# A change to a kernel

A Trainium2 kernel in Tile for eight cores. Each change is traced through the code before it is run; then its result is given, and at the end why.

## The reference

~~~python
import numpy as np
import jax
import jax.numpy as jnp
def _softmax(x, axis=-1):
    return jax.nn.softmax(x, axis=axis)
def _gelu(x):
    return jax.nn.gelu(x, approximate=True)
def _silu(x):
    return jax.nn.silu(x)
def _sigmoid(x):
    return jax.nn.sigmoid(x)
def _layernorm(x, axis=-1, eps=1e-05):
    m = jnp.mean(x, axis=axis, keepdims=True)
    v = jnp.var(x, axis=axis, keepdims=True)
    return (x - m) / jnp.sqrt(v + eps)
def _scatter_add(tgt, idx, src, axis=0):
    return tgt.at[idx].add(src)
def _segment_sum(src, seg, n):
    return jax.ops.segment_sum(src, seg, n)
kernel_name = 'mk_prb_d1_jaxref_r8_0e9f28'
def setup_float32(seed: int=0):
    np.random.seed(seed)
    _w = jnp.asarray
    def _L0_attn_setup():
        import jax, jax.numpy as jnp
        import numpy as np
        N_EMBD = 128
        N_HEAD = 16
        HEAD_DIM = N_EMBD // N_HEAD
        LATENT_DIM = N_EMBD // 2
        B, T = (4, 256)
        key = jax.random.key(0)
        ks = jax.random.split(key, 5)
        def init(k, fan_in, fan_out):
            bound = 1.0 / np.sqrt(fan_in)
            return jax.random.uniform(k, (fan_in, fan_out), jnp.float32, -bound, bound)
        return {'x': jax.random.normal(ks[0], (B, T, N_EMBD), jnp.float32), 'Wc_down': init(ks[1], N_EMBD, LATENT_DIM), 'Wq_up': init(ks[2], LATENT_DIM, N_EMBD), 'Wkv_up': init(ks[3], LATENT_DIM, 2 * HEAD_DIM), 'Wc_proj': init(ks[4], N_EMBD, N_EMBD)}
    _L0_attn_in = _L0_attn_setup()
    def _L0_ffn_setup():
        import jax, jax.numpy as jnp
        import numpy as np
        B, S, D = (2, 256, 128)
        E, K, DFF = (8, 2, 4 * 128)
        EPS_GATE = 1e-08
        EPS_LN = 1e-05
        key = jax.random.key(0)
        ks = jax.random.split(key, 4)
        scaled = lambda k, shape, fan: jax.random.normal(k, shape, jnp.float32) / np.sqrt(fan).astype(np.float32)
        return {'x': jax.random.normal(ks[0], (B, S, D), jnp.float32), 'Wg': scaled(ks[1], (D, E), D), 'bg': jnp.zeros((E,), jnp.float32), 'W1': scaled(ks[2], (E, D, DFF), D), 'b1': jnp.zeros((E, DFF), jnp.float32), 'W2': scaled(ks[3], (E, DFF, D), DFF), 'b2': jnp.zeros((E, D), jnp.float32), 'gamma': jnp.ones((D,), jnp.float32), 'beta': jnp.zeros((D,), jnp.float32)}
    _L0_ffn_in = _L0_ffn_setup()
    _d = {'L0_attn_x': _L0_attn_in['x'], 'L0_attn_Wc_down': _L0_attn_in['Wc_down'], 'L0_attn_Wq_up': _L0_attn_in['Wq_up'], 'L0_attn_Wkv_up': _L0_attn_in['Wkv_up'], 'L0_attn_Wc_proj': _L0_attn_in['Wc_proj'], 'L0_ffn_Wg': _L0_ffn_in['Wg'], 'L0_ffn_bg': _L0_ffn_in['bg'], 'L0_ffn_W1': _L0_ffn_in['W1'], 'L0_ffn_b1': _L0_ffn_in['b1'], 'L0_ffn_W2': _L0_ffn_in['W2'], 'L0_ffn_b2': _L0_ffn_in['b2'], 'L0_ffn_gamma': _L0_ffn_in['gamma'], 'L0_ffn_beta': _L0_ffn_in['beta']}
    _x0 = _d['L0_attn_x']
    _d['L0_attn_x'] = jax.random.normal(jax.random.fold_in(jax.random.key(0), 1), (16, 512, 128), dtype=_x0.dtype)
    del _x0
    return _d
def reference_float32(L0_attn_x, L0_attn_Wc_down, L0_attn_Wq_up, L0_attn_Wkv_up, L0_attn_Wc_proj, L0_ffn_Wg, L0_ffn_bg, L0_ffn_W1, L0_ffn_b1, L0_ffn_W2, L0_ffn_b2, L0_ffn_gamma, L0_ffn_beta):
    def _L0_attn_ref(x, Wc_down, Wq_up, Wkv_up, Wc_proj):
        import jax, jax.numpy as jnp
        import numpy as np
        N_EMBD = 128
        N_HEAD = 16
        HEAD_DIM = N_EMBD // N_HEAD
        LATENT_DIM = N_EMBD // 2
        B, T = (4, 256)
        Bsz, Tlen, C = x.shape
        latent = x @ Wc_down
        q = (latent @ Wq_up).reshape(Bsz, Tlen, N_HEAD, HEAD_DIM)
        kv = latent @ Wkv_up
        k, v = (kv[..., :HEAD_DIM], kv[..., HEAD_DIM:])
        scale = 1.0 / np.sqrt(HEAD_DIM)
        att = jnp.einsum('bthd,bsd->bhts', q, k) * scale
        causal = jnp.tril(jnp.ones((Tlen, Tlen), dtype=bool))
        att = jnp.where(causal[None, None], att, -jnp.inf)
        att = jax.nn.softmax(att, axis=-1)
        y = jnp.einsum('bhts,bsd->bthd', att, v).reshape(Bsz, Tlen, C)
        return y @ Wc_proj
    def _L0_ffn_ref(x, Wg, bg, W1, b1, W2, b2, gamma, beta):
        import jax, jax.numpy as jnp
        import numpy as np
        B, S, D = (2, 256, 128)
        E, K, DFF = (8, 2, 4 * 128)
        EPS_GATE = 1e-08
        EPS_LN = 1e-05
        b, s, d = x.shape
        xf = x.reshape(-1, d)
        T = xf.shape[0]
        num_experts = Wg.shape[1]
        logits = xf @ Wg + bg
        w = jax.nn.softmax(logits, axis=-1)
        top_w, top_idx = jax.lax.top_k(w, K)
        top_w = top_w / (top_w.sum(axis=-1, keepdims=True) + EPS_GATE)
        cw = jnp.zeros((T, num_experts), xf.dtype).at[jnp.arange(T)[:, None], top_idx].add(top_w)
        out = jnp.zeros_like(xf)
        for e in range(num_experts):
            h = jax.nn.gelu(xf @ W1[e] + b1[e], approximate=False)
            y = h @ W2[e] + b2[e]
            out = out + cw[:, e:e + 1] * y
        mu = out.mean(axis=-1, keepdims=True)
        var = out.var(axis=-1, keepdims=True)
        out = (out - mu) / jnp.sqrt(var + EPS_LN) * gamma + beta
        return out.reshape(b, s, d)
    x = L0_attn_x
    xn = _layernorm(x, axis=-1)
    x = x + _L0_attn_ref(xn, L0_attn_Wc_down, L0_attn_Wq_up, L0_attn_Wkv_up, L0_attn_Wc_proj) + _L0_ffn_ref(xn, L0_ffn_Wg, L0_ffn_bg, L0_ffn_W1, L0_ffn_b1, L0_ffn_W2, L0_ffn_b2, L0_ffn_gamma, L0_ffn_beta)
    return x
_drawn_inputs = setup_float32
def setup_float32(seed=0):
    import zlib
    import numpy as np
    out = dict(_drawn_inputs(seed))
    spreads = {'L0_ffn_bg': (0.0, 0.435),
     'L0_ffn_b1': (0.0, 0.8),
     'L0_ffn_b2': (0.0, 0.605),
     'L0_ffn_gamma': (1.0, 0.6),
     'L0_ffn_beta': (0.0, 0.8)}
    factors = {'L0_attn_Wc_down': 3.915,
     'L0_attn_Wq_up': 8.0,
     'L0_attn_Wkv_up': 3.992,
     'L0_attn_Wc_proj': 3.981}
    for name, (base, spread) in spreads.items():
        noise = np.random.default_rng([zlib.crc32(name.encode()), seed]).standard_normal(out[name].shape)
        drawn = base * np.exp(spread * noise) if base else spread * noise
        out[name] = jnp.asarray(drawn.astype(out[name].dtype))
    for name, factor in factors.items():
        out[name] = (out[name] * factor).astype(out[name].dtype)
    return out
def setup_inputs():
    return {k: jnp.asarray(v).astype(jnp.bfloat16) for k, v in setup_float32(0).items()}
def reference(**inputs):
    out = reference_float32(**{k: v.astype(jnp.float32) for k, v in inputs.items()})
    return jax.tree.map(lambda v: v.astype(jnp.bfloat16), out)
~~~

## The kernel

This version passes the check below. Lines that stand in the diff are not repeated here, as marked.

~~~python
import numpy as np
import ml_dtypes
import concourse.bass as bass
import concourse.tile as tile
from concourse import mybir
F32 = mybir.dt.float32
BF = mybir.dt.bfloat16
F16 = mybir.dt.float16
ACTF = mybir.ActivationFunctionType
ALU = mybir.AluOpType
AX = mybir.AxisListType
NB = 2
NT = 4
NTB = NB * NT
# ... lines 15 to 68 stand in the diff
        nc.sync.dma_start(out=bgb[:], in_=ins["L0_ffn_bg"].rearrange("(o e) -> o e", o=1).broadcast_to([128, 8]))
        w1 = wp.tile([128, NE, 512], BF, name="w1")
        nc.sync.dma_start(out=w1[:], in_=ins["L0_ffn_W1"].rearrange("e c f -> c e f"))
        w2 = wp.tile([128, NE, 4, 128], BF, name="w2")
        nc.scalar.dma_start(out=w2[:], in_=ins["L0_ffn_W2"].rearrange("e (k p) c -> p e k c", p=128))
        b1r = wp.tile([32, 128], BF, name="b1r")
        nc.sync.dma_start(out=b1r[:], in_=ins["L0_ffn_b1"].rearrange("e (k p) -> (e k) p", p=128))
        b2 = wp.tile([8, 128], BF, name="b2")
        nc.sync.dma_start(out=b2[:], in_=ins["L0_ffn_b2"][:, :])
        wpj = wp.tile([128, 128], BF, name="wpj")
        nc.sync.dma_start(out=wpj[:], in_=ins["L0_attn_Wc_proj"][:, :])
        gam = wp.tile([128, 128], BF, name="gam")
# ... lines 81 to 87 stand in the diff
        wkrep = wp.tile([64, 16, 8], BF, name="wkrep")
        nc.gpsimd.tensor_copy(out=wkrep[:], in_=wkv[:, None, 0:8].broadcast_to([64, 16, 8]))
        def rstd_of(var_ap, n, tag):
# ... lines 91 to 97 stand in the diff
        for b in range(NB):
            st = kp.tile([128, 4, 6], F32, tag="st")
            mv = kp.tile([128, 4, 2], F32, tag="mv")
            for i in range(4):
                nc.vector.bn_stats(out=st[:, i, :], in_=x_sb[:, 4 * b + i, :])
            for i in range(4):
                nc.vector.bn_aggr(out=mv[:, i, :], in_=st[:, i, :])
            rs = rstd_of(mv[:, :, 1], 4, "x")
# ... lines 106 to 137 stand in the diff
        lg = ap.tile([128, NTB, 8], F32, name="lg")
        nc.vector.tensor_tensor(out=lg[:], in0=gp[:], in1=bgb[:, None, :].broadcast_to([128, NTB, 8]), op=ALU.add)
        mx8 = ap.tile([128, NTB, 8], F32, name="mx8")
        ix8 = ap.tile([128, NTB, 8], mybir.dt.uint32, name="ix8")
        for t in range(NTB):
            nc.vector.max_with_indices(out_max=mx8[:, t, :], out_indices=ix8[:, t, :], in_=lg[:, t, :])
        ixf = ap.tile([128, NTB, 2], F32, name="ixf")
        nc.vector.tensor_copy(out=ixf[:], in_=ix8[:, :, 0:2])
        pe8 = ap.tile([128, NTB, 8], F32, name="pe8")
        nc.vector.tensor_tensor(out=pe8[:], in0=mx8[:], in1=mx8[:, :, 0:1].broadcast_to([128, NTB, 8]), op=ALU.subtract)
        nc.scalar.activation(out=pe8[:], in_=pe8[:], func=ACTF.Exp)
        sm = ap.tile([128, NTB], F32, name="sm")
        nc.vector.tensor_reduce(out=sm[:], in_=pe8[:], axis=AX.X, op=ALU.add)
        rsm = ap.tile([128, NTB], F32, name="rsm")
        nc.vector.reciprocal(out=rsm[:], in_=sm[:])
        w12 = ap.tile([128, NTB, 2], F32, name="w12")
        nc.vector.tensor_tensor(out=w12[:], in0=pe8[:, :, 0:2], in1=rsm[:, :, None].broadcast_to([128, NTB, 2]), op=ALU.mult)
        den = ap.tile([128, NTB], F32, name="den")
        nc.vector.tensor_reduce(out=den[:], in_=w12[:], axis=AX.X, op=ALU.add)
        nc.vector.tensor_scalar(out=den[:], in0=den[:], scalar1=1e-8, scalar2=None, op0=ALU.add)
        nc.vector.reciprocal(out=den[:], in_=den[:])
# ... lines 159 to 165 stand in the diff
        nc.vector.tensor_tensor(out=oh[:], in0=oh[:], in1=w12[:, :, 1:2].broadcast_to([128, NTB, 8]), op=ALU.mult)
# ... lines 167 to 288 stand in the diff
            cc.remote_dma_broadcast_einops(every[:], osb[:].rearrange("p a b -> p (a b)"), remote_sem=recv, repeat="R p f -> S p R f")
            cc.wait_inc(recv, 16, acquire=[every[:]])
        nc.sync.dma_start(out=out.rearrange("(r b) (i p) c -> p r (b i) c", r=8, p=128),
                          in_=every[:].rearrange("p r (g c) -> p r g c", g=NTB))
~~~

## The check

Each version is built for the chip and then run in the instruction-level simulator with its race detector on. The run must end, and the outputs must be finite and agree with the reference within bounds. A version can fail by a data race, a semaphore race, a deadlock, NaN or inf, wrong values, a read of memory that it has not written, or a refusal by the build. The simulator fills memory that was never written with NaN and refuses most reads of bytes that still belong to an earlier tile. Tile gives a tile its slot at its first write; tiles of one tag take their slots in the order in which the code first writes them, while other ready work may be reordered; a deadlock over slots is found when the kernel is built.

## Change 1, to the kernel above

~~~diff
--- before.py
+++ after.py
@@ -15,54 +15,73 @@
 NE = 8
 def input_shard_spec():
     return {"L0_attn_x": (("core_a", "core_b", "hbm"), None, None)}
+BIG = 59904.0
 def _consts(nc):
     ident = np.eye(128, dtype=np.float16)
     p = np.arange(128)
-    sel = np.zeros((128, 4, 128), np.float32)
-    for i in range(4):
-        sel[p % 32 == i, i, :] = -1.0
-    e = np.zeros((128, 4, 128), np.float32)
-    mk = np.zeros((128, 4, 128), np.float32)
-    mk2 = np.zeros((128, 4, 128), np.float32)
-    s = np.arange(128)
+    r = np.arange(32)
+    em = np.zeros((128, 4, 128), np.float32)
     for a in range(4):
-        e[p, a, 32 * a + p % 32] = 1.0
-        mk2[:, a, :] = np.where(s[None, :] < (32 * a + p % 32)[:, None], -1e30, 0.0)
-        mk[:, a, :] = np.where(s[None, :] > (32 * a + p % 32)[:, None], -1e30, 0.0)
-    big = np.concatenate([sel.reshape(128, -1), e.reshape(128, -1), mk.reshape(128, -1), mk2.reshape(128, -1)], 1)
+        em[p, a, 32 * a + p % 32] = 1.0
+    tri1 = np.where(r[None, :] > (p % 32)[:, None], -1e30, 0.0)
+    tri2 = np.where(r[None, :] < (p % 32)[:, None], -1e30, 0.0)
+    big = np.concatenate([em.reshape(128, -1), tri1, tri2], 1)
     pm = np.zeros((128, 16), np.float32)
-    for i in range(4):
+    for i in range(3):
         pm[(p // 8) % 4 == i, i] = 1.0
-    pm[:, 4:12] = np.arange(8)[None, :]
-    pm[:, 12] = -0.5
-    return (nc.inline_tensor(ident, name="c_ident"),
+        pm[p % 32 == 24 + i, 3 + i] = -1.0
+    pm[:, 6:14] = np.arange(8)[None, :]
+    pm[:, 14] = -0.5
+    t = np.arange(128)
+    dm = np.zeros((128, 128), np.float16)
+    ind = np.zeros((4, 512), np.float16)
+    wx = np.zeros((4, 2, 128), np.float32)
+    for a in range(4):
+        dm[p % 32 == 28 + a, :] = np.where(t // 32 > a, -BIG, 0.0)[None, :]
+        ind[a] = np.tile(t // 32 == a, 4)
+        wx[a, :, p % 32 == 28 + a] = BIG
+    ih = np.concatenate([ident, dm], 1)
+    return (nc.inline_tensor(ih, name="c_ih"),
             nc.inline_tensor(big.astype(ml_dtypes.bfloat16), name="c_big"),
-            nc.inline_tensor(pm, name="c_pm"))
+            nc.inline_tensor(pm, name="c_pm"),
+            nc.inline_tensor(ind, name="c_ind"),
+            nc.inline_tensor(wx.astype(ml_dtypes.bfloat16).reshape(4, 256), name="c_wx"))
 def kernel(tc, ins, outs):
     nc = tc.nc
     out = outs[0]
-    d_ident, d_big, d_pm = _consts(nc)
+    d_ih, d_big, d_pm, d_ind, d_wx = _consts(nc)
     x_d = ins["L0_attn_x"]
     with tc.sbuf_pool(name="w", bufs=1) as wp, tc.sbuf_pool(name="act", bufs=1) as ap, \
             tc.sbuf_pool(name="work", bufs=3) as kp, tc.sbuf_pool(name="pp", bufs=2) as pp, \
             tc.psum_pool(name="ps", bufs=1) as ps:
         x_sb = ap.tile([128, NTB, 128], BF, name="x_sb")
         xv = x_d.rearrange("b (i p) c -> p (b i) c", p=128)
-        nc.sync.dma_start(out=x_sb[:, 0:4, :], in_=xv[:, 0:4, :])
-        nc.scalar.dma_start(out=x_sb[:, 4:8, :], in_=xv[:, 4:8, :])
+        for h in range(4):
+            (nc.sync if h % 2 == 0 else nc.scalar).dma_start(out=x_sb[:, 2 * h:2 * h + 2, :], in_=xv[:, 2 * h:2 * h + 2, :])
         pm = wp.tile([128, 16], F32, name="pm")
         nc.sync.dma_start(out=pm[:], in_=d_pm[:, :])
-        ident = wp.tile([128, 128], F16, name="ident")
-        nc.scalar.dma_start(out=ident[:], in_=d_ident[:, :])
+        cih = wp.tile([128, 2, 128], F16, name="cih")
+        nc.scalar.dma_start(out=cih[:], in_=d_ih[:, :].rearrange("p (a b) -> p a b", a=2))
+        ident, dm = cih[:, 0], cih[:, 1]
         wc = wp.tile([128, 64], BF, name="wc")
         nc.sync.dma_start(out=wc[:], in_=ins["L0_attn_Wc_down"][:, :])
         wq = wp.tile([64, 128], BF, name="wq")
         nc.scalar.dma_start(out=wq[:], in_=ins["L0_attn_Wq_up"][:, :])
         wkv = wp.tile([64, 16], BF, name="wkv")
         nc.sync.dma_start(out=wkv[:], in_=ins["L0_attn_Wkv_up"][:, :])
-        cbig = wp.tile([128, 4, 4, 128], BF, name="cbig")
-        nc.scalar.dma_start(out=cbig[:], in_=d_big[:, :].rearrange("p (a b c) -> p a b c", a=4, b=4))
-        sel, em, mk, mk2 = cbig[:, 0], cbig[:, 1], cbig[:, 2], cbig[:, 3]
+        latT = ap.tile([68, NB, 512], F16, name="latT")
+        wqx = wp.tile([68, 2, 4, 32], BF, name="wqx")
+        nc.gpsimd.memset(wqx[0:64], 0.0)
+        for b in range(NB):
+            nc.scalar.dma_start(out=latT[64:68, b, :], in_=d_ind[:, :])
+        nc.scalar.dma_start(out=wqx[64:68], in_=d_wx[:, :].rearrange("p (x j r) -> p x j r", x=2, j=4))
+        cbig = wp.tile([128, 576], BF, name="cbig")
+        nc.scalar.dma_start(out=cbig[:], in_=d_big[:, :])
+        em = cbig[:, 0:512].rearrange("p (a t) -> p a t", a=4)
+        tri1, tri2 = cbig[:, 512:544], cbig[:, 544:576]
+        wqv = wq[:].rearrange("p (j i d) -> p j i d", j=4, i=4)
+        nc.gpsimd.tensor_copy(out=wqx[0:64, 0, :, 0:24].rearrange("p j (i d) -> p j i d", i=3), in_=wqv[:, :, 0:3, :])
+        nc.gpsimd.tensor_copy(out=wqx[0:64, 1, :, 0:8], in_=wqv[:, :, 3, :])
         wg = wp.tile([128, 8], BF, name="wg")
         nc.sync.dma_start(out=wg[:], in_=ins["L0_ffn_Wg"][:, :])
         bgb = wp.tile([128, 8], BF, name="bgb")
@@ -81,7 +100,7 @@
         nc.sync.dma_start(out=gam[:], in_=ins["L0_ffn_gamma"].rearrange("(o e) -> o e", o=1).broadcast_to([128, 128]))
         bet = wp.tile([128, 128], BF, name="bet")
         nc.sync.dma_start(out=bet[:], in_=ins["L0_ffn_beta"].rearrange("(o e) -> o e", o=1).broadcast_to([128, 128]))
-        m_all = ap.tile([128, NTB, 128], F16, name="m_all")
+        m_all = ap.tile([128, NTB, 160], F16, name="m_all")
         nc.gpsimd.memset(m_all[:], 0.0)
         vaug = ap.tile([128, NTB, 16], F16, name="vaug")
         nc.gpsimd.memset(vaug[:], 1.0)
@@ -91,7 +110,7 @@
             t = kp.tile([128, n], F32, tag="ve" + tag, name="ve" + tag)
             nc.vector.tensor_scalar(out=t[:], in0=var_ap, scalar1=1e-5, scalar2=None, op0=ALU.add)
             r = kp.tile([128, n], F32, tag="rs" + tag, name="rs" + tag)
-            nc.gpsimd.tensor_tensor(out=r[:], in0=t[:], in1=pm[:, 12:13].broadcast_to([128, n]), op=ALU.pow)
+            nc.gpsimd.tensor_tensor(out=r[:], in0=t[:], in1=pm[:, 14:15].broadcast_to([128, n]), op=ALU.pow)
             return r
         xn = ap.tile([128, NTB, 128], F16, name="xn")
         xT = ap.tile([128, NTB, 128], F16, name="xT")
@@ -106,32 +125,36 @@
             for i in range(4):
                 nc.vector.tensor_scalar(out=xn[:, 4 * b + i, :], in0=x_sb[:, 4 * b + i, :], scalar1=mv[:, i, 0:1],
                                         scalar2=rs[:, i:i + 1], op0=ALU.subtract, op1=ALU.mult)
-            tp = ps.tile([128, 4, 128], F16, tag="misc", bufs=2, name="tp")
+            tp = ps.tile([128, 4, 128], F16, tag="s2", bufs=3, name="tp")
             for i in range(4):
                 nc.tensor.transpose(out=tp[:, i, :], in_=xn[:, 4 * b + i, :], identity=ident[:])
             nc.scalar.copy(out=xT[:, 4 * b:4 * b + 4, :], in_=tp[:])
-        latT = ap.tile([64, NB, 512], F16, name="latT")
-        qT = ap.tile([128, NB, 512], F16, name="qT")
+        qx = ap.tile([128, 2, NB, 512], F16, name="qx")
         krep = ap.tile([128, NB, 512], F16, name="krep")
-        km = ap.tile([128, 4, NB, 512], F16, name="km")
+        km = ap.tile([128, 3, NB, 512], F16, name="km")
+        kd = ap.tile([128, 3, NB, 512], F16, name="kd")
         for b in range(NB):
-            lp = ps.tile([64, 512], F32, tag="misc", bufs=2, name="lp")
+            lp = ps.tile([64, 512], F32, tag="s2", bufs=3, name="lp")
             nc.tensor.matmul(lp[:], lhsT=wc[:], rhs=xT[:, 4 * b:4 * b + 4, :], start=True, stop=True)
-            nc.scalar.copy(out=latT[:, b, :], in_=lp[:])
-            qp = ps.tile([128, 512], F32, tag="s1", bufs=3, name="qp")
-            nc.tensor.matmul(qp[:], lhsT=wq[:], rhs=latT[:, b, :], start=True, stop=True)
-            nc.scalar.copy(out=qT[:, b, :], in_=qp[:])
-            kq = ps.tile([128, 512], F32, tag="s1", bufs=3, name="kq")
-            nc.tensor.matmul(kq[:], lhsT=wkrep[:].rearrange("p a b -> p (a b)"), rhs=latT[:, b, :], start=True, stop=True)
+            nc.scalar.copy(out=latT[0:64, b, :], in_=lp[:])
+            qp = ps.tile([128, 2, 512], F32, tag="s1", bufs=2, name="qp")
+            for v in range(2):
+                nc.tensor.matmul(qp[:, v, :], lhsT=wqx[:, v].rearrange("p j r -> p (j r)"), rhs=latT[:, b, :], start=True, stop=True)
+            nc.scalar.copy(out=qx[:, :, b, :], in_=qp[:])
+            kq = ps.tile([128, 512], F32, tag="s2", bufs=3, name="kq")
+            nc.tensor.matmul(kq[:], lhsT=wkrep[:].rearrange("p a b -> p (a b)"), rhs=latT[0:64, b, :], start=True, stop=True)
             nc.vector.tensor_copy(out=krep[:, b, :], in_=kq[:])
-            for i in range(4):
-                nc.vector.tensor_scalar(out=km[:, i, b, :], in0=krep[:, b, :], scalar1=pm[:, i:i + 1], scalar2=None, op0=ALU.mult)
-            vp = ps.tile([128, 4, 8], F32, tag="misc", bufs=2, name="vp")
-            for i in range(4):
-                nc.tensor.matmul(vp[:, i, :], lhsT=latT[:, b, 128 * i:128 * i + 128], rhs=wkv[:, 8:16],
+            for i in range(3):
+                nc.vector.tensor_scalar(out=km[:, i, b, :], in0=krep[:, b, :], scalar1=pm[:, i:i + 1], scalar2=pm[:, 3 + i:4 + i],
+                                        op0=ALU.mult, op1=ALU.add)
+                nc.gpsimd.tensor_tensor(out=kd[:, i, b, :].rearrange("p (k s) -> p k s", k=4), in0=km[:, i, b, :].rearrange("p (k s) -> p k s", k=4),
+                                        in1=dm[:, None, :].broadcast_to([128, 4, 128]), op=ALU.add)
+            vp = ps.tile([128, 4, 8], F32, tag="s2", bufs=3, name="vp")
+            for i in range(4):
+                nc.tensor.matmul(vp[:, i, :], lhsT=latT[0:64, b, 128 * i:128 * i + 128], rhs=wkv[:, 8:16],
                                  start=(i == 0), stop=(i == 3), skip_group_check=True)
             nc.vector.tensor_copy(out=vaug[:, 4 * b:4 * b + 4, 0:8], in_=vp[:])
-        gp = ps.tile([128, NTB, 8], F32, tag="misc", bufs=2, name="gp")
+        gp = ps.tile([128, NTB, 8], F32, tag="s2", bufs=3, name="gp")
         for t in range(NTB):
             nc.tensor.matmul(gp[:, t, :], lhsT=xT[:, t, :], rhs=wg[:], start=(t == 0), stop=(t == NTB - 1),
                              skip_group_check=True)
@@ -159,7 +182,7 @@
         nc.vector.tensor_tensor(out=w12[:], in0=w12[:], in1=den[:, :, None].broadcast_to([128, NTB, 2]), op=ALU.mult)
         cw = ap.tile([128, NTB, 8], F32, name="cw")
         oh = ap.tile([128, NTB, 8], F32, name="oh")
-        io8 = pm[:, None, 4:12].broadcast_to([128, NTB, 8])
+        io8 = pm[:, None, 6:14].broadcast_to([128, NTB, 8])
         nc.vector.tensor_tensor(out=cw[:], in0=ixf[:, :, 0:1].broadcast_to([128, NTB, 8]), in1=io8, op=ALU.is_equal)
         nc.vector.tensor_tensor(out=cw[:], in0=cw[:], in1=w12[:, :, 0:1].broadcast_to([128, NTB, 8]), op=ALU.mult)
         nc.vector.tensor_tensor(out=oh[:], in0=ixf[:, :, 1:2].broadcast_to([128, NTB, 8]), in1=io8, op=ALU.is_equal)
@@ -167,122 +190,216 @@
         nc.vector.tensor_tensor(out=cw[:], in0=cw[:], in1=oh[:], op=ALU.add)
         cwh = ap.tile([128, NTB, 8], F16, name="cwh")
         nc.vector.tensor_copy(out=cwh[:], in_=cw[:])
-        cwt_p = ps.tile([8, NTB, 128], F16, tag="misc", bufs=2, name="cwt_p")
+        cwt_p = ps.tile([8, NTB, 128], F16, tag="s2", bufs=3, name="cwt_p")
         for t in range(NTB):
             nc.tensor.transpose(out=cwt_p[:, t, :], in_=cwh[:, t, :], identity=ident[:])
         cwT = ap.tile([8, NTB, 128], F16, name="cwT")
         nc.vector.tensor_copy(out=cwT[:], in_=cwt_p[:])
         b1h = ap.tile([32, 128], F16, name="b1h")
         nc.vector.tensor_copy(out=b1h[:], in_=b1r[:])
-        b1p = ps.tile([128, 32], F16, tag="misc", bufs=2, name="b1p")
+        b1p = ps.tile([128, 32], F16, tag="s2", bufs=3, name="b1p")
         nc.tensor.transpose(out=b1p[:], in_=b1h[:], identity=ident[0:32, 0:32])
         b1T = ap.tile([128, 32], F32, name="b1T")
         nc.vector.tensor_copy(out=b1T[:], in_=b1p[:])
         acc = ap.tile([128, NTB, 128], F32, name="acc")
-        def ffn(b):
-            for e in range(NE):
-                hT = kp.tile([128, 4, 512], BF, tag="hT", bufs=2, name="hT")
+        hTs = {}
+        def ffn_h(e, b):
+            if b == 0:
+                hTs[e] = kp.tile([128, 4, NB, 512], BF, tag="hT", bufs=2, name="hT")
+            for k in range(4):
+                hp = ps.tile([128, 512], F32, tag="s2", bufs=3, name="hp")
+                nc.tensor.matmul(hp[:], lhsT=w1[:, e, 128 * k:128 * k + 128], rhs=xT[:, 4 * b:4 * b + 4, :],
+                                 start=True, stop=True)
+                nc.scalar.activation(out=hTs[e][:, k, b, :], in_=hp[:], func=ACTF.Gelu, bias=b1T[:, 4 * e + k:4 * e + k + 1])
+        def ffn_y(e):
+            hT = hTs.pop(e)
+            yp = ps.tile([128, NTB, 128], F32, tag="s1", bufs=2, name="yp")
+            for t in range(NTB):
                 for k in range(4):
-                    hp = ps.tile([128, 512], F32, tag="s2", bufs=3, name="hp")
-                    nc.tensor.matmul(hp[:], lhsT=w1[:, e, 128 * k:128 * k + 128], rhs=xT[:, 4 * b:4 * b + 4, :],
-                                     start=True, stop=True)
-                    nc.scalar.activation(out=hT[:, k, :], in_=hp[:], func=ACTF.Gelu, bias=b1T[:, 4 * e + k:4 * e + k + 1])
-                yp = ps.tile([128, 4, 128], F32, tag="s1", bufs=3, name="yp")
-                for t in range(4):
-                    for k in range(4):
-                        nc.tensor.matmul(yp[:, t, :], lhsT=hT[:, k, 128 * t:128 * t + 128], rhs=w2[:, e, k, :],
-                                         start=(t == 0 and k == 0), stop=(t == 3 and k == 3), skip_group_check=True)
-                cwb = cw[:, 4 * b:4 * b + 4, e:e + 1].broadcast_to([128, 4, 128])
-                if e == 0:
-                    nc.vector.tensor_tensor(out=acc[:, 4 * b:4 * b + 4, :], in0=yp[:], in1=cwb, op=ALU.mult)
-                else:
-                    tm = kp.tile([128, 4, 128], F32, tag="tm", bufs=2, name="tm")
-                    nc.vector.tensor_tensor(out=tm[:], in0=yp[:], in1=cwb, op=ALU.mult)
-                    nc.gpsimd.tensor_tensor(out=acc[:, 4 * b:4 * b + 4, :], in0=acc[:, 4 * b:4 * b + 4, :], in1=tm[:], op=ALU.add)
-            bp = ps.tile([128, 4, 128], F32, tag="s1", bufs=3, name="bp")
-            for t in range(4):
-                nc.tensor.matmul(bp[:, t, :], lhsT=cwT[:, 4 * b + t, :], rhs=b2[:], start=(t == 0), stop=(t == 3),
+                    nc.tensor.matmul(yp[:, t, :], lhsT=hT[:, k, t // 4, 128 * (t % 4):128 * (t % 4) + 128], rhs=w2[:, e, k, :],
+                                     start=(t % 4 == 0 and k == 0), stop=(t % 4 == 3 and k == 3), skip_group_check=True)
+            cwb = cw[:, :, e:e + 1].broadcast_to([128, NTB, 128])
+            if e == 0:
+                nc.vector.tensor_tensor(out=acc[:], in0=yp[:], in1=cwb, op=ALU.mult)
+            else:
+                tm = kp.tile([128, NTB, 128], F32, tag="tm", bufs=2, name="tm")
+                nc.vector.tensor_tensor(out=tm[:], in0=yp[:], in1=cwb, op=ALU.mult)
+                nc.gpsimd.tensor_tensor(out=acc[:], in0=acc[:], in1=tm[:], op=ALU.add)
+        def ffn_end():
+            bp = ps.tile([128, NTB, 128], F32, tag="s1", bufs=2, name="bp")
+            for t in range(NTB):
+                nc.tensor.matmul(bp[:, t, :], lhsT=cwT[:, t, :], rhs=b2[:], start=(t % 4 == 0), stop=(t % 4 == 3),
                                  skip_group_check=True)
-            a4 = acc[:, 4 * b:4 * b + 4, :]
-            nc.vector.tensor_tensor(out=a4, in0=a4, in1=bp[:], op=ALU.add)
-            st = kp.tile([128, 4, 6], F32, tag="st")
-            mv = kp.tile([128, 4, 2], F32, tag="mv")
-            for t in range(4):
-                nc.vector.bn_stats(out=st[:, t, :], in_=acc[:, 4 * b + t, :])
-            for t in range(4):
+            nc.vector.tensor_tensor(out=acc[:], in0=acc[:], in1=bp[:], op=ALU.add)
+            st = kp.tile([128, NTB, 6], F32, tag="st8", bufs=1)
+            mv = kp.tile([128, NTB, 2], F32, tag="mv8", bufs=1)
+            for t in range(NTB):
+                nc.vector.bn_stats(out=st[:, t, :], in_=acc[:, t, :])
+            for t in range(NTB):
                 nc.vector.bn_aggr(out=mv[:, t, :], in_=st[:, t, :])
-            rs = rstd_of(mv[:, :, 1], 4, "x")
-            for t in range(4):
-                nc.vector.tensor_scalar(out=acc[:, 4 * b + t, :], in0=acc[:, 4 * b + t, :], scalar1=mv[:, t, 0:1],
+            rs = rstd_of(mv[:, :, 1], NTB, "f")
+            for t in range(NTB):
+                nc.vector.tensor_scalar(out=acc[:, t, :], in0=acc[:, t, :], scalar1=mv[:, t, 0:1],
                                         scalar2=rs[:, t:t + 1], op0=ALU.subtract, op1=ALU.mult)
-            nc.gpsimd.tensor_tensor(out=a4, in0=a4, in1=gam[:, None, :].broadcast_to([128, 4, 128]), op=ALU.mult)
-            nc.gpsimd.tensor_tensor(out=a4, in0=a4, in1=bet[:, None, :].broadcast_to([128, 4, 128]), op=ALU.add)
-            nc.gpsimd.tensor_tensor(out=a4, in0=a4, in1=x_sb[:, 4 * b:4 * b + 4, :], op=ALU.add)
+            nc.gpsimd.tensor_tensor(out=acc[:], in0=acc[:], in1=gam[:, None, :].broadcast_to([128, NTB, 128]), op=ALU.mult)
+            nc.gpsimd.tensor_tensor(out=acc[:], in0=acc[:], in1=bet[:, None, :].broadcast_to([128, NTB, 128]), op=ALU.add)
+            nc.gpsimd.tensor_tensor(out=acc[:], in0=acc[:], in1=x_sb[:], op=ALU.add)
         osb = ap.tile([128, NTB, 128], BF, name="osb")
-        def attn(b, tb):
+        yT_all = ap.tile([128, NTB, 128], F16, name="yT_all")
+        pend_out = []
+        ffn_ended = [False]
+        def kvar(i):
+            return 0 if i == 3 else i
+        def qvar(i):
+            return 1 if i == 3 else 0
+        def s1_job(b, tb, i0, J0):
             g = 4 * b + tb
             L = 128 * (tb + 1)
             hpb = 512 // L
-            nsb = tb + 1
             q0 = 128 * tb
-            for i0 in range(0, 4, hpb):
-                for J in range(4):
-                    r = slice(32 * J, 32 * J + 32)
-                    s1 = ps.tile([128, 512], F32, tag="s1", bufs=3, name="s1")
-                    for u in range(hpb):
-                        nc.tensor.matmul(s1[:, u * L:(u + 1) * L], lhsT=qT[r, b, q0:q0 + 128], rhs=km[r, i0 + u, b, 0:L],
-                                         start=(u == 0), stop=False, skip_group_check=True)
-                    for u in range(hpb):
-                        for a in range(4):
-                            nc.tensor.matmul(s1[:, u * L + L - 128 + 32 * a:u * L + L], lhsT=em[r, a, :], rhs=mk[r, a, 32 * a:128],
-                                             start=False, stop=(u == hpb - 1 and a == 3), skip_group_check=True)
-                    c0 = 32 * J + i0
-                    nc.vector.tensor_reduce(out=m_all[:, g, c0:c0 + hpb],
-                                            in_=s1[:, 0:hpb * L].rearrange("p (u l) -> p u l", l=L), axis=AX.X, op=ALU.max)
-            mp = ps.tile([128, 128], F16, tag="misc", bufs=2, name="mp")
-            nc.tensor.transpose(out=mp[:], in_=m_all[:, g, :], identity=ident[:])
-            mT = kp.tile([128, 128], F16, tag="mT", name="mT")
-            nc.vector.tensor_copy(out=mT[:], in_=mp[:])
-            P = pp.tile([128, nsb, 16, 128], BF, tag="P", name="P")
-            yp = ps.tile([128, 16, 9], F32, tag="misc", bufs=2, name="ya")
-            first = True
-            for sb in range(nsb):
-                for J in range(4):
-                    r = slice(32 * J, 32 * J + 32)
-                    s2 = ps.tile([128, 4, 128], F32, tag="s2", bufs=3, name="s2")
-                    for i in range(4):
-                        nc.tensor.matmul(s2[:, i, :], lhsT=km[r, i, b, 128 * sb:128 * sb + 128], rhs=qT[r, b, q0:q0 + 128],
-                                         start=(i == 0), stop=False, skip_group_check=True)
+            s1 = ps.tile([128, 2, 512], F32, tag="s1", bufs=2, name="s1")
+            rr = [slice(32 * (J0 + j), 32 * (J0 + j) + 32) for j in range(2)]
+            for u in range(hpb):
+                i = i0 + u
+                if tb > 0:
+                    for j in range(2):
+                        nc.tensor.matmul(s1[:, j, u * L:u * L + L - 128], lhsT=qx[rr[j], qvar(i), b, q0:q0 + 128],
+                                         rhs=km[rr[j], kvar(i), b, 0:L - 128], start=(u == 0), stop=False, skip_group_check=True)
+                for j in range(2):
+                    nc.tensor.matmul(s1[:, j, u * L + L - 128:u * L + L], lhsT=qx[rr[j], qvar(i), b, q0:q0 + 128],
+                                     rhs=kd[rr[j], kvar(i), b, L - 128:L], start=(tb == 0 and u == 0), stop=False, skip_group_check=True)
+            sv = s1[:, :, 0:hpb * L].rearrange("p j (u l) -> p j u l", l=L)
+            for a in range(4):
+                c = L - 128 + 32 * a
+                for j in range(2):
+                    nc.tensor.matmul(sv[:, j, :, c:c + 32], lhsT=em[rr[j], a, :], rhs=tri1[rr[j], None, :].broadcast_to([32, hpb, 32]),
+                                     start=False, stop=(a == 3), skip_group_check=True)
+            nc.vector.tensor_reduce(out=m_all[:, g, 24 + 32 * J0:88 + 32 * J0].rearrange("p (j r) -> p j r", j=2)[:, :, i0:i0 + hpb], in_=sv, axis=AX.X, op=ALU.max)
+        def m_job(b, tb):
+            g = 4 * b + tb
+            mp = ps.tile([128, 2, 128], F16, tag="s2", bufs=3, name="mp")
+            nc.tensor.transpose(out=mp[:, 0, :], in_=m_all[:, g, 0:128], identity=ident[:])
+            nc.tensor.transpose(out=mp[:, 1, :], in_=m_all[:, g, 3:131], identity=ident[:])
+            q2 = kp.tile([128, 2, 128], F16, tag="q2", name="q2")
+            nc.vector.tensor_tensor(out=q2[:], in0=mp[:], in1=qx[:, :, b, 128 * tb:128 * tb + 128], op=ALU.add)
+            return q2
+        def s2_job(b, tb, sb, J0, q2, P):
+            src = kd if sb == tb else km
+            rr = [slice(32 * (J0 + j), 32 * (J0 + j) + 32) for j in range(2)]
+            ts = []
+            for j in range(2):
+                s2 = ps.tile([128, 4, 128], F32, tag="s2", bufs=3, name="s2")
+                ts.append(s2)
+            for i in range(4):
+                for j in range(2):
+                    nc.tensor.matmul(ts[j][:, i, :], lhsT=src[rr[j], kvar(i), b, 128 * sb:128 * sb + 128], rhs=q2[rr[j], qvar(i), :],
+                                     start=(i == 0), stop=(sb != tb and i == 3), skip_group_check=True)
+            if sb == tb:
+                for a in range(4):
+                    for j in range(2):
+                        nc.tensor.matmul(ts[j][:, :, 32 * a:32 * a + 32], lhsT=em[rr[j], a, :],
+                                         rhs=tri2[rr[j], None, :].broadcast_to([32, 4, 32]), start=False, stop=(a == 3), skip_group_check=True)
+            for j in range(2):
+                nc.scalar.activation(out=P[:, sb, 4 * (J0 + j):4 * (J0 + j) + 4, :], in_=ts[j][:], func=ACTF.Exp,
+                                     scale=float(1.0 / np.sqrt(8.0)))
+        def pv_job(b, tb, sb, P, ya):
+            for h in range(16):
+                nc.tensor.matmul(ya[:, h, :], lhsT=P[:, sb, h, :], rhs=vaug[:, 4 * b + sb, 0:9],
+                                 start=(sb == 0 and h == 0), stop=(sb == tb and h == 15), skip_group_check=True)
+        def fin_job(b, tb, ya):
+            g = 4 * b + tb
+            rl = kp.tile([128, 16], F32, tag="rl", name="rl")
+            nc.vector.reciprocal(out=rl[:], in_=ya[:, :, 8])
+            yn = kp.tile([128, 16, 8], F16, tag="yn", name="yn")
+            nc.vector.tensor_tensor(out=yn[:], in0=ya[:, :, 0:8], in1=rl[:, :, None].broadcast_to([128, 16, 8]), op=ALU.mult)
+            yt_p = ps.tile([128, 128], F16, tag="s2", bufs=3, name="yt_p")
+            nc.tensor.transpose(out=yt_p[:], in_=yn[:].rearrange("p a b -> p (a b)"), identity=ident[:])
+            nc.vector.tensor_copy(out=yT_all[:, g, :], in_=yt_p[:])
+            if ffn_ended[0]:
+                out_job(g)
+            else:
+                pend_out.append(g)
+        def out_job(g):
+            op = ps.tile([128, 128], F32, tag="s2", bufs=3, name="op")
+            nc.tensor.matmul(op[:], lhsT=yT_all[:, g, :], rhs=wpj[:], start=True, stop=True)
+            nc.vector.tensor_tensor(out=osb[:, g, :], in0=op[:], in1=acc[:, g, :], op=ALU.add)
+        steps = [(b, tb) for tb in (3, 2, 1, 0) for b in range(NB)]
+        s1q = []
+        for n, (b, tb) in enumerate(steps):
+            hpb = 4 // (tb + 1)
+            groups = [(i0, J0) for i0 in range(0, 4, hpb) for J0 in (0, 2)]
+            for (i0, J0) in groups:
+                s1q.append((n, i0, J0))
+        ffq = [(e, b) for e in range(NE) for b in range(NB)]
+        tD, tA = 0.0, 0.0
+        LAG = 2
+        n2, sub2 = 0, 0
+        s1_left = {n: sum(1 for q in s1q if q[0] == n) for n in range(len(steps))}
+        s1_done_at = {}
+        emitted = 0
+        st2 = {}
+        pend_pv = []
+        ffn_done = False
+        y_pend = None
+        while s1q or n2 < len(steps) or ffq:
+            ready2 = n2 < len(steps) and n2 in s1_done_at and (emitted - s1_done_at[n2] >= LAG or not s1q)
+            if s1q and (tD <= tA or (not ready2 and not ffq)):
+                n, i0, J0 = s1q.pop(0)
+                b, tb = steps[n]
+                s1_job(b, tb, i0, J0)
+                emitted += 1
+                hpb = 4 // (tb + 1)
+                tD += 1.15 if tb != 2 else 0.9
+                s1_left[n] -= 1
+                if s1_left[n] == 0:
+                    s1_done_at[n] = emitted
+                    st2[n] = m_job(b, tb)
+                    tD += 0.35
+                continue
+            if ready2:
+                b, tb = steps[n2]
+                if sub2 == 0:
+                    P = pp.tile([128, 4, 16, 128], BF, tag="P", name="P")
+                    ya = ps.tile([128, 16, 9], F32, tag="ya", bufs=1, name="ya")
+                sb, J0 = sub2 // 2, 2 * (sub2 % 2)
+                s2_job(b, tb, sb, J0, st2[n2], P)
+                tA += 1.0
+                if pend_pv:
+                    pend_pv.pop(0)()
+                if sub2 % 2 == 1:
+                    def f(b=b, tb=tb, sb=sb, P=P, ya=ya):
+                        pv_job(b, tb, sb, P, ya)
+                        if sb == tb:
+                            fin_job(b, tb, ya)
+                    pend_pv.append(f)
                     if sb == tb:
-                        for a in range(4):
-                            n = 32 * (a + 1)
-                            nc.tensor.matmul(s2[:, :, 0:n], lhsT=em[r, a, :], rhs=mk2[r, a:a + 1, 0:n].broadcast_to([32, 4, n]),
-                                             start=False, stop=False, skip_group_check=True)
-                    for i in range(4):
-                        nc.tensor.matmul(s2[:, i, :], lhsT=sel[r, i, :], rhs=mT[r, :], start=False, stop=(i == 3),
-                                         skip_group_check=True)
-                    pj = P[:, sb, 4 * J:4 * J + 4, :]
-                    nc.scalar.activation(out=pj, in_=s2[:], func=ACTF.Exp, scale=float(1.0 / np.sqrt(8.0)))
-                    for i in range(4):
-                        nc.tensor.matmul(yp[:, 4 * J + i, :], lhsT=P[:, sb, 4 * J + i, :], rhs=vaug[:, 4 * b + sb, 0:9],
-                                         start=first, stop=(sb == tb and J == 3 and i == 3), skip_group_check=True)
-                        first = False
-            rl = kp.tile([128, 16], F32, tag="rl", name="rl")
-            nc.vector.reciprocal(out=rl[:], in_=yp[:, :, 8])
-            yn = kp.tile([128, 16, 8], F16, tag="yn", name="yn")
-            nc.vector.tensor_tensor(out=yn[:], in0=yp[:, :, 0:8], in1=rl[:, :, None].broadcast_to([128, 16, 8]), op=ALU.mult)
-            yt_p = ps.tile([128, 128], F16, tag="misc", bufs=2, name="yt_p")
-            nc.tensor.transpose(out=yt_p[:], in_=yn[:].rearrange("p a b -> p (a b)"), identity=ident[:])
-            yT = kp.tile([128, 128], F16, tag="yT", name="yT")
-            nc.vector.tensor_copy(out=yT[:], in_=yt_p[:])
-            op = ps.tile([128, 128], F32, tag="misc", bufs=2, name="op")
-            nc.tensor.matmul(op[:], lhsT=yT[:], rhs=wpj[:], start=True, stop=True)
-            nc.vector.tensor_tensor(out=osb[:, g, :], in0=op[:], in1=acc[:, g, :], op=ALU.add)
-        ffn(0)
-        ffn(1)
-        for b in range(NB):
-            for tb in range(NT):
-                attn(b, tb)
+                        tD += 1.0
+                sub2 += 1
+                if sub2 == 2 * (tb + 1):
+                    sub2 = 0
+                    n2 += 1
+                continue
+            if ffq:
+                e, b = ffq.pop(0)
+                ffn_h(e, b)
+                tA += 2.3
+                if y_pend is not None and b == 0:
+                    ffn_y(y_pend)
+                    tD += 1.2
+                    y_pend = None
+                if b == 1:
+                    y_pend = e
+                if not ffq:
+                    ffn_y(y_pend)
+                    ffn_end()
+                    ffn_ended[0] = True
+                    for g in pend_out:
+                        out_job(g)
+                    tD += 7
+                continue
+            tA = tD + 0.01
+        for f in pend_pv:
+            f()
         every = ap.tile([128, 8, NTB * 128], BF, name="every")
         with tc.collective(replica_groups=[list(range(8))], shared_outs=[every[:]], sems=1) as cc:
             (recv,) = cc.sems
~~~

### Trace

1. Hunks in order.
 - `_consts`: new `em`, `tri1`, `tri2`, `pm` columns, `dm`, `ind`, `wx`.
 - Loads: x in four DMAs; `cih`; `latT` grows to 68 rows; new `wqx`; `cbig` becomes 576 wide.
 - `m_all` becomes 160 wide; the pow column moves to 14.
 - Projection: `qx` (two variants), `km` (three), `kd` (new); the `misc` tag moves to `s2`, and `s1` becomes two banks with bufs=2.
 - Gate: `io8` moves to 6:14.
 - FFN: split into `ffn_h`, `ffn_y`, `ffn_end`; `hT` holds both batches.
 - Attention: split into s1, m, s2, pv, fin and out jobs, driven by a build-time loop with `pend_pv`, `st2`, `pend_out`; new tag `ya`, bufs=1.

2. PSUM space. `s1` holds [128,2,512] F32, 4096 B or two banks, times 2 = 4 banks; `yp` and `bp` at 8*128*4 = 4096 B match. `s2` has three one-bank slots; its largest tiles are `hp` at 2048 B and `cwt_p` at 8*128*2 = 2048 B. `ya` is 576 B, one bank. The sum is 4+3+1 = 8, exactly full. SBUF: `every` 16 KiB, two P at 16 KiB, two `hT` at 8 KiB, w1 and w2 8 KiB each and `km`/`kd` 6 KiB each leave the total far below the usable 208 KiB.

3. Is every row of the 68-row contraction written? `latT[64:68, b, :]` comes from `d_ind` for both b, and `latT[0:64, b, :]` from the copy of `lp`. `wqx[0:64]` is memset, then partly overwritten by two gpsimd copies; `wqx[64:68]` comes from `d_wx` (4x256 seen as 2x4x32). The gpsimd copies follow the memset on one engine; Tile tracks that overlap and supplies the wait. `wqv` splits 128 as 4x4x8, so variant 0 row 32j+8i+d holds head 4j+i for i<3, and variant 1 row 32j+d holds head 4j+3. All bytes have a writer.

4. Do the large constants survive? 59904 = 1.828125*2^15, with 1.828125 = 1+106/128: exact in bf16 and below the fp16 maximum of 65504. Row 28+a of `qx` is ind*BIG, with zero weights from rows 0..63, so it is 59904 exactly when the query's 32-block is a, else 0. `km` at rows 28+a: `pm[p,i]` is 0 there, since (28//8)%4 = 3 and i<3, and the added scalar is -1 only at 24+i. Hence km is 0 and kd is -BIG where key block > a. Masked product: about -3.6e9, finite in fp32; unmasked entries get zero.

5. s1 for tb=0, J0=0: hpb=4, L=128. `start` is set at u=0 on each bank j; u=1..3 find cleared bits and overwrite. For tb=1: L=256, hpb=2; the first write is columns 0:128 with start, then 128:256, then u=1 at 256:384 and 384:512. For tb=3: 0:384 with start, then 384:512. The triangular matmul adds at `c = L - 128 + 32*a`; em puts row r at query 32a+r, and `tri1` is -1e30 for key>query inside the diagonal 32-block. Together with step 4 the mask is causal. Could two row tiles meet in one bank? `s1[:, j, ...]` puts row group J0+j in bank j only, and the slot's next user waits for the reduce. Closed by the index j.

6. Where do the maxima land? The reduce over `sv`, [128,2,hpb,L], gives 24+32J+i; the slice at J0=2 is 88:152, inside 160. The transpose of 0:128 puts head i at row 32J+24+i; the transpose of 3:131 puts head 3, column 32J+27, at row 32J+24. `km[:,i]` has -1 at row 24+i, so heads 0..2 subtract their own maximum; head 3 uses `kvar(3)=0`, -1 at row 24, with variant 1. Stray maxima in variant 1 sit at rows 21..23, where `pm[:,0]` is 0, and in variant 0 at other rows of 24..27, where km is 0. The zero memset covers the rest. During s1, `qx` rows 24..27 are zero, so the -1 adds nothing.

7. s2: output partition is key, column is query. `em` with `tri2` places -1e30 where query<key within block a; kd handles key block > query block, because `q2` row 28+a is qx plus a zero from m. For sb<tb `km` has no mask and `stop` falls at i==3. The bank starts at i==0. Two s2 tiles of three slots hold one row group each. Exp of huge negatives is 0, and the row's own maximum, subtracted before Exp, keeps the denominator positive. Finite.

8. Does `q2`, three slots, run ahead far enough to deadlock? By hand: three s1 jobs with one ffn_h lead to tD=3.45, tA=2.3. Step 0's eighth s1 is emitted=8; its s2 starts at 10. During its 8 subjobs emitted reaches 16, which makes q2 of step 1. In the middle, step 3's m_job comes at emitted=32 while step 2 ends. Near the end step 5 is in s2 while step 7 finishes s1, step 6 having finished its s1 just before: three live. The count never needs a fourth before the first's readers stand in the code.

9. `ya` has one slot. Step n's last pv and fin are deferred into step n+1's sub 0 by `pend_pv.pop(0)()`, before n+1's first pv is appended at sub 1. So first writes follow the old `fin_job` reads in code, and no cycle arises. P of n+1 is written while P of n is still read: two slots. P of n+2 comes after. The defaults `P=P, ya=ya` bind the right tiles.

10. FFN. h(e+1,0) precedes y(e), so two `hT` live in two slots. At (7,0) y(6) runs; at (7,1) `y_pend` is 7 and the empty queue runs y(7), then `ffn_end`. `yp` starts at t=0 and t=4, one per bank. The first `acc` write is a multiplication at e==0.

11. Is every output block written? Each g goes once through `fin_job`, to `pend_out` or directly to `out_job`; the last f runs in `for f in pend_pv`. If the loop empties s1 and s2 first, the remaining ffq runs, and after `ffn_end` the `for g in pend_out` loop flushes `pend_out`, when `acc` is final. All eight g of `osb` are written before the collective.

12. Operand legality. `q2` takes one PSUM input; gpsimd reads only SBUF (`km`, `dm`, `tm`, `acc` among others); the DVE pairs start at partition 0; the two pointer scalars of `km` are both F32. `qp` and `yp` are read across two banks, and the Trainium skill says trn2 allows several PSUM banks in one instruction. The transpose writes of `mp` have even length and aligned starts. `None` inside an index of a derived AP (`tri1[rr[j], None, :]`) is a builder matter; nothing printed speaks against it.

13. Weighing: no fault was found. The riskiest access is the shifted transpose `m_all[:, g, 3:131]` with head 3's variant, closed by `pm[p % 32 == 24 + i, 3 + i] = -1.0` and `kvar`. Remaining doubt lies in build rules on new patterns and in slot scheduling. The forecast is a pass.

Verdict before the run: it passes the check (chance of passing: 85 in 100).

### Result

The version passed the check.

## Why change 1 passed

A near version gave wrong values:

~~~text
AssertionError: relative error 1.464428e-01 > 2e-2
assert 0.14644278799365518 < 0.02
~~~

From that version to this one:

~~~diff
--- before.py
+++ after.py
@@ -246,4 +246,7 @@
             nc.gpsimd.tensor_tensor(out=acc[:], in0=acc[:], in1=x_sb[:], op=ALU.add)
         osb = ap.tile([128, NTB, 128], BF, name="osb")
+        yT_all = ap.tile([128, NTB, 128], F16, name="yT_all")
+        pend_out = []
+        ffn_ended = [False]
         def kvar(i):
             return 0 if i == 3 else i
@@ -312,8 +315,12 @@
             yt_p = ps.tile([128, 128], F16, tag="s2", bufs=3, name="yt_p")
             nc.tensor.transpose(out=yt_p[:], in_=yn[:].rearrange("p a b -> p (a b)"), identity=ident[:])
-            yT = kp.tile([128, 128], F16, tag="yT", name="yT")
-            nc.vector.tensor_copy(out=yT[:], in_=yt_p[:])
+            nc.vector.tensor_copy(out=yT_all[:, g, :], in_=yt_p[:])
+            if ffn_ended[0]:
+                out_job(g)
+            else:
+                pend_out.append(g)
+        def out_job(g):
             op = ps.tile([128, 128], F32, tag="s2", bufs=3, name="op")
-            nc.tensor.matmul(op[:], lhsT=yT[:], rhs=wpj[:], start=True, stop=True)
+            nc.tensor.matmul(op[:], lhsT=yT_all[:, g, :], rhs=wpj[:], start=True, stop=True)
             nc.vector.tensor_tensor(out=osb[:, g, :], in0=op[:], in1=acc[:, g, :], op=ALU.add)
         steps = [(b, tb) for tb in (3, 2, 1, 0) for b in range(NB)]
@@ -386,4 +393,7 @@
                     ffn_y(y_pend)
                     ffn_end()
+                    ffn_ended[0] = True
+                    for g in pend_out:
+                        out_job(g)
                     tD += 7
                 continue
~~~

The easiest place to break was the final sum: `osb[:, g, :]` adds `acc[:, g, :]`, and `acc` is complete only after `ffn_end`. The loop is a build-time program, and reads take the value that stands at that point in the code. Walking the `tD`/`tA` counters by hand (not run), the fins of steps 0 to 6 are emitted before `ffn_end`: step 0's after `ffn_y` of experts 0 to 2, step 6's after experts 0 to 4.

The near version issued `op` and the addition inside `fin_job`, so those seven blocks took unfinished expert sums, without the `b2` term, LayerNorm, `gam`, `bet` or residual. `acc` had been written by the `e == 0` product, so the values were finite; the run shows relative error 0.146 against 2e-2. Only step 7, popped after the loop, would have been right.

In the passing version `pend_out.append(g)` holds a block until `ffn_ended[0] = True`, and `for g in pend_out` emits the addition after `ffn_end()`. `yT_all`, one slice per g, keeps the attention result until then. The deciding rule is that tile dependencies follow written order, so a read placed before the last write gets the earlier value, with no race to report.

On a chip. No chip run of this version is shown, and a pass in the simulator leaves that open.

The trace in hindsight. Step 11 decided it: each g goes "to `pend_out` or directly to `out_job`", after `acc` is final. The recount agrees: seven blocks wait in `pend_out`, and step 7's g = 4 goes directly. Step 8's figures hold when recounted: s2 starts at `emitted` 10, step 3's `m_job` is at 32, and at most three `q2` are live. Step 12 left `None` inside an index of a derived view to the builder, a guess; the pass settles that doubt, and the slot scheduling that step 13 left open, for the build.

To carry over. When a build-time schedule interleaves two streams that meet in one buffer, find for each consumer whether its emission stands after the last write of that buffer in the code; a partial accumulator gives finite wrong values and no race.
